# Two-slot buffer for gathered embedding rows, with gathers running a tile further ahead and the batch-tile loops unrolled

A Trainium2 kernel in raw Bass, reviewed for correctness before it was run.

## The reference

~~~python
import numpy as np
import jax
import jax.numpy as jnp
def _softmax(x, axis=-1):
    return jax.nn.softmax(x, axis=axis)
def _gelu(x):
    return jax.nn.gelu(x, approximate=True)
def _silu(x):
    return jax.nn.silu(x)
def _sigmoid(x):
    return jax.nn.sigmoid(x)
def _layernorm(x, axis=-1, eps=1e-05):
    m = jnp.mean(x, axis=axis, keepdims=True)
    v = jnp.var(x, axis=axis, keepdims=True)
    return (x - m) / jnp.sqrt(v + eps)
def _scatter_add(tgt, idx, src, axis=0):
    return tgt.at[idx].add(src)
def _segment_sum(src, seg, n):
    return jax.ops.segment_sum(src, seg, n)
kernel_name = 'mk_dlrm_tower_d1_rec_r8_7775a5'
def setup_inputs(seed: int=0):
    np.random.seed(seed)
    _w = jnp.asarray
    def _rec_inputs():
        import jax
        import jax.numpy as jnp
        _tk = jax.random.key(seed)
        ids = jnp.stack([jax.random.randint(jax.random.fold_in(_tk, 200 + f), (512,), 0, v, jnp.int32) for f, v in enumerate([125000, 12500, 12500, 12500, 1250, 1250, 1250, 1250, 1000, 12500, 1000, 1000, 1000, 1250, 12500, 1250, 1000, 1250, 1250, 12500, 12500, 12500, 1000, 1000, 1000, 1000])], axis=1)
        tbl_0 = 0.05 * jax.random.normal(jax.random.fold_in(_tk, 500 + 0), (125000, 128), jnp.float32)
        tbl_1 = 0.05 * jax.random.normal(jax.random.fold_in(_tk, 500 + 1), (12500, 128), jnp.float32)
        tbl_2 = 0.05 * jax.random.normal(jax.random.fold_in(_tk, 500 + 2), (12500, 128), jnp.float32)
        tbl_3 = 0.05 * jax.random.normal(jax.random.fold_in(_tk, 500 + 3), (12500, 128), jnp.float32)
        tbl_4 = 0.05 * jax.random.normal(jax.random.fold_in(_tk, 500 + 4), (1250, 128), jnp.float32)
        tbl_5 = 0.05 * jax.random.normal(jax.random.fold_in(_tk, 500 + 5), (1250, 128), jnp.float32)
        tbl_6 = 0.05 * jax.random.normal(jax.random.fold_in(_tk, 500 + 6), (1250, 128), jnp.float32)
        tbl_7 = 0.05 * jax.random.normal(jax.random.fold_in(_tk, 500 + 7), (1250, 128), jnp.float32)
        tbl_8 = 0.05 * jax.random.normal(jax.random.fold_in(_tk, 500 + 8), (1000, 128), jnp.float32)
        tbl_9 = 0.05 * jax.random.normal(jax.random.fold_in(_tk, 500 + 9), (12500, 128), jnp.float32)
        tbl_10 = 0.05 * jax.random.normal(jax.random.fold_in(_tk, 500 + 10), (1000, 128), jnp.float32)
        tbl_11 = 0.05 * jax.random.normal(jax.random.fold_in(_tk, 500 + 11), (1000, 128), jnp.float32)
        tbl_12 = 0.05 * jax.random.normal(jax.random.fold_in(_tk, 500 + 12), (1000, 128), jnp.float32)
        tbl_13 = 0.05 * jax.random.normal(jax.random.fold_in(_tk, 500 + 13), (1250, 128), jnp.float32)
        tbl_14 = 0.05 * jax.random.normal(jax.random.fold_in(_tk, 500 + 14), (12500, 128), jnp.float32)
        tbl_15 = 0.05 * jax.random.normal(jax.random.fold_in(_tk, 500 + 15), (1250, 128), jnp.float32)
        tbl_16 = 0.05 * jax.random.normal(jax.random.fold_in(_tk, 500 + 16), (1000, 128), jnp.float32)
        tbl_17 = 0.05 * jax.random.normal(jax.random.fold_in(_tk, 500 + 17), (1250, 128), jnp.float32)
        tbl_18 = 0.05 * jax.random.normal(jax.random.fold_in(_tk, 500 + 18), (1250, 128), jnp.float32)
        tbl_19 = 0.05 * jax.random.normal(jax.random.fold_in(_tk, 500 + 19), (12500, 128), jnp.float32)
        tbl_20 = 0.05 * jax.random.normal(jax.random.fold_in(_tk, 500 + 20), (12500, 128), jnp.float32)
        tbl_21 = 0.05 * jax.random.normal(jax.random.fold_in(_tk, 500 + 21), (12500, 128), jnp.float32)
        tbl_22 = 0.05 * jax.random.normal(jax.random.fold_in(_tk, 500 + 22), (1000, 128), jnp.float32)
        tbl_23 = 0.05 * jax.random.normal(jax.random.fold_in(_tk, 500 + 23), (1000, 128), jnp.float32)
        tbl_24 = 0.05 * jax.random.normal(jax.random.fold_in(_tk, 500 + 24), (1000, 128), jnp.float32)
        tbl_25 = 0.05 * jax.random.normal(jax.random.fold_in(_tk, 500 + 25), (1000, 128), jnp.float32)
        _rk = jax.random.fold_in(_tk, 7)
        r_dense_features = -0.000520686 + 1.00062 * jax.random.normal(jax.random.fold_in(_rk, 101), (512, 128), jnp.float32)
        W_top1 = 0.0405887 * jax.random.normal(jax.random.fold_in(_tk, 801), (607, 512), jnp.float32)
        W_top2 = 0.0441942 * jax.random.normal(jax.random.fold_in(_tk, 802), (512, 256), jnp.float32)
        W_top3 = 0.0625 * jax.random.normal(jax.random.fold_in(_tk, 803), (256, 1), jnp.float32)
        b_top1 = jnp.zeros((512,), jnp.float32)
        b_top2 = jnp.zeros((256,), jnp.float32)
        return (r_dense_features, ids, tbl_0, tbl_1, tbl_2, tbl_3, tbl_4, tbl_5, tbl_6, tbl_7, tbl_8, tbl_9, tbl_10, tbl_11, tbl_12, tbl_13, tbl_14, tbl_15, tbl_16, tbl_17, tbl_18, tbl_19, tbl_20, tbl_21, tbl_22, tbl_23, tbl_24, tbl_25, W_top1, b_top1, W_top2, b_top2, W_top3)
    r_dense_features, ids, tbl_0, tbl_1, tbl_2, tbl_3, tbl_4, tbl_5, tbl_6, tbl_7, tbl_8, tbl_9, tbl_10, tbl_11, tbl_12, tbl_13, tbl_14, tbl_15, tbl_16, tbl_17, tbl_18, tbl_19, tbl_20, tbl_21, tbl_22, tbl_23, tbl_24, tbl_25, W_top1, b_top1, W_top2, b_top2, W_top3 = _rec_inputs()
    def _L0_rec_setup():
        import jax, jax.numpy as jnp
        import numpy as np
        F = 26
        key = jax.random.key(seed)
        k1, k2 = jax.random.split(key)
        B, D = (2048, 128)
        dense_features = jax.random.normal(k1, (B, D), dtype=jnp.float32)
        sparse_features = jax.random.normal(k2, (B, F, D), dtype=jnp.float32)
        return {'dense_features': dense_features, 'sparse_features': sparse_features}
    _L0_rec_all = _L0_rec_setup()
    _L0_rec_in = {k: v for k, v in _L0_rec_all.items() if k in ()}
    del _L0_rec_all
    return {'r_dense_features': r_dense_features, 'ids': ids, 'tbl_0': tbl_0, 'tbl_1': tbl_1, 'tbl_2': tbl_2, 'tbl_3': tbl_3, 'tbl_4': tbl_4, 'tbl_5': tbl_5, 'tbl_6': tbl_6, 'tbl_7': tbl_7, 'tbl_8': tbl_8, 'tbl_9': tbl_9, 'tbl_10': tbl_10, 'tbl_11': tbl_11, 'tbl_12': tbl_12, 'tbl_13': tbl_13, 'tbl_14': tbl_14, 'tbl_15': tbl_15, 'tbl_16': tbl_16, 'tbl_17': tbl_17, 'tbl_18': tbl_18, 'tbl_19': tbl_19, 'tbl_20': tbl_20, 'tbl_21': tbl_21, 'tbl_22': tbl_22, 'tbl_23': tbl_23, 'tbl_24': tbl_24, 'tbl_25': tbl_25, 'W_top1': W_top1, 'b_top1': b_top1, 'W_top2': W_top2, 'b_top2': b_top2, 'W_top3': W_top3}
def reference(r_dense_features, ids, tbl_0, tbl_1, tbl_2, tbl_3, tbl_4, tbl_5, tbl_6, tbl_7, tbl_8, tbl_9, tbl_10, tbl_11, tbl_12, tbl_13, tbl_14, tbl_15, tbl_16, tbl_17, tbl_18, tbl_19, tbl_20, tbl_21, tbl_22, tbl_23, tbl_24, tbl_25, W_top1, b_top1, W_top2, b_top2, W_top3):
    import jax
    import jax.numpy as jnp
    def _L0_rec_ref(dense_features, sparse_features):
        import jax, jax.numpy as jnp
        import numpy as np
        F = 26
        B, D = dense_features.shape
        combined = jnp.concatenate((dense_features[:, None, :], sparse_features), axis=1)
        interactions = jnp.einsum('bfd,bgd->bfg', combined, combined)
        iu, ju = jnp.triu_indices(F + 1, k=1)
        interactions_flat = interactions[:, iu, ju]
        return jnp.concatenate((dense_features, interactions_flat), axis=1)
    e = jnp.stack([tbl_0[ids[:, 0]], tbl_1[ids[:, 1]], tbl_2[ids[:, 2]], tbl_3[ids[:, 3]], tbl_4[ids[:, 4]], tbl_5[ids[:, 5]], tbl_6[ids[:, 6]], tbl_7[ids[:, 7]], tbl_8[ids[:, 8]], tbl_9[ids[:, 9]], tbl_10[ids[:, 10]], tbl_11[ids[:, 11]], tbl_12[ids[:, 12]], tbl_13[ids[:, 13]], tbl_14[ids[:, 14]], tbl_15[ids[:, 15]], tbl_16[ids[:, 16]], tbl_17[ids[:, 17]], tbl_18[ids[:, 18]], tbl_19[ids[:, 19]], tbl_20[ids[:, 20]], tbl_21[ids[:, 21]], tbl_22[ids[:, 22]], tbl_23[ids[:, 23]], tbl_24[ids[:, 24]], tbl_25[ids[:, 25]]], axis=1)
    z = _L0_rec_ref(r_dense_features, e)
    z = z.reshape(z.shape[0], -1)
    h = jnp.concatenate([z, r_dense_features], axis=1)
    h = jnp.maximum(h @ W_top1 + b_top1, 0.0)
    h = jnp.maximum(h @ W_top2 + b_top2, 0.0)
    y = h @ W_top3
    return y
_drawn_inputs = setup_inputs
def setup_inputs(seed=0):
    import zlib
    import numpy as np
    out = dict(_drawn_inputs(seed))
    spreads = {'b_top1': (0.0, 0.1), 'b_top2': (0.0, 0.1)}
    factors = {}
    for name, (base, spread) in spreads.items():
        noise = np.random.default_rng([zlib.crc32(name.encode()), seed]).standard_normal(out[name].shape)
        drawn = base * np.exp(spread * noise) if base else spread * noise
        out[name] = jnp.asarray(drawn.astype(out[name].dtype))
    for name, factor in factors.items():
        out[name] = (out[name] * factor).astype(out[name].dtype)
    return out
~~~

## The kernel before

This version passed the check below.

~~~python
import concourse.bass as bass
from concourse import mybir
from contextlib import ExitStack
BATCH = 512
DIM = 128
TABLES = 26
FEATS = TABLES + 1
ROWS = 128
TILES = BATCH // ROWS
HID1, HID2 = 512, 256
PAIRS = FEATS * (FEATS - 1) // 2
TABLE_BUFS = 3
PICKED = [8, 10, 11, 12, 16, 22, 23]
PICKS = len(PICKED)
PICK_VOCAB = 1000
PICK_CHUNKS = 8
PICK_PARTS = PICK_VOCAB // PICK_CHUNKS
PIECES = 2
GATHERED = [i for i in range(TABLES) if i not in PICKED]
FIXED = 1 + PICKS
SLOTS = [0] + [i + 1 for i in PICKED] + [i + 1 for i in GATHERED]
RING = 4
GROUP_SIZES = [4, 3, 3, 3, 2, 2, 1, 1]
GROUPS = [range(sum(GROUP_SIZES[:g]), sum(GROUP_SIZES[:g + 1])) for g in range(len(GROUP_SIZES))]
BUNCH = 16
BUNCHES = ROWS // BUNCH
USES = len(GROUPS) + BUNCHES
assert sum(GROUP_SIZES) == len(GATHERED) and USES % RING == 0 and len(GROUPS) % RING == 0
WD_AT = 2
EARLY, LATE = range(0, 4), range(4, 8)
GROUPS_AFTER_PICK = [(), (0,), (1,), (2,), (3,4), (5,), (6, 7)]
SPAN = (FEATS - 1) // 2
ROUND_CHUNKS = 3
ROUND_COLS = FEATS // ROUND_CHUNKS
ROUND_ROWS = ROUND_COLS * SPAN
PITCH = FEATS + SPAN
assert FEATS % 2 and ROUND_CHUNKS * ROUND_COLS == FEATS
STAGE_PARTS = [(0, SPAN + 1, 0, SPAN, 0), (SPAN + 1, FEATS, 1, FEATS - 1, SPAN + 1), (0, SPAN, SPAN + 1, FEATS, FEATS)]
QUADS, QUAD = 4, 32
PAIR_ROWS = FEATS - 1
QUAD_CHUNKS = -(-PAIR_ROWS // QUADS)
H1_TILES = HID1 // 128
H2_TILES = HID2 // 128
def dlrm_tower(nc, dense_t, ids, ids_picked, tables, w_dense, w_round, w_quad, b1, w2, b2, w3, pairs_dram, out):
    fp32 = mybir.dt.float32
    fp32r = mybir.dt.float32r
    i32 = mybir.dt.int32
    ALU = mybir.AluOpType
    ACT = mybir.ActivationFunctionType
    ctx = ExitStack()
    with ctx:
        def sb(name, shape, dt=fp32):
            return ctx.enter_context(nc.sbuf_tensor(name, shape, dt))
        def bank(name):
            return ctx.enter_context(nc.psum_tensor(name, [128, 512], fp32))
        def sem(name):
            return ctx.enter_context(nc.semaphore(name))
        idx = sb("idx", [ROWS, TILES, TABLES], i32)
        emb = sb("emb", [ROWS, len(GATHERED), DIM])
        fixedT = sb("fixedT", [DIM, FIXED, BATCH])
        embT = sb("embT", [DIM, ROWS, FEATS])
        pick_ids = sb("pick_ids", [PICK_PARTS, PICKS, BATCH], i32)
        vocab = sb("vocab", [PICK_PARTS, PICK_CHUNKS])
        one_hot = [sb(f"one_hot{b}", [PICK_PARTS, PICK_CHUNKS, BATCH], fp32r) for b in range(2)]
        table = sb("table", [PICK_PARTS, TABLE_BUFS, PICK_CHUNKS * DIM])
        high = [sb(f"high{b}", [PICK_PARTS, PICK_CHUNKS * DIM], fp32r) for b in range(2)]
        low = [sb(f"low{b}", [PICK_PARTS, PICK_CHUNKS * DIM], fp32r) for b in range(2)]
        stage = sb("stage", [FEATS, FEATS, ROWS])
        z_round = sb("z_round", [ROUND_ROWS, TILES - 1, ROUND_CHUNKS, ROWS])
        z_quad = sb("z_quad", [128, QUAD_CHUNKS, ROWS])
        h1 = sb("h1", [128, H1_TILES, ROWS])
        h2 = sb("h2", [128, H2_TILES, ROWS])
        y = sb("y", [1, BATCH])
        wd_in2 = sb("wd_in2", [DIM, 2, HID1])
        wd_sb = sb("wd_sb", [DIM, HID1])
        w_round_sb = sb("w_round_sb", [ROUND_ROWS, ROUND_CHUNKS, HID1])
        w_quad_sb = sb("w_quad_sb", [128, QUAD_CHUNKS, HID1])
        w2_sb = sb("w2_sb", [128, H1_TILES, HID2])
        w3_sb = sb("w3_sb", [128, H2_TILES])
        b1_sb = sb("b1_sb", [128, H1_TILES])
        b2_sb = sb("b2_sb", [128, H2_TILES])
        ident = sb("ident", [128, 128])
        ring = [bank(f"ring{b}") for b in range(RING)]
        ps_h1 = [bank(f"ps_h1{b}") for b in range(2)]
        ps_h2 = [bank(f"ps_h2{m}") for m in range(H2_TILES)]
        ps_y = ps_h2[0][0:1, ROWS:2 * ROWS]
        ps_pick = ps_h2
        idx0_in = sem("idx0_in")
        idx_in = sem("idx_in")
        dense_in = sem("dense_in")
        pick_ids_in = [sem(f"pick_ids_in{i}") for i in range(PICKS)]
        table_in = [sem(f"table_in{i}") for i in range(PICKS)]
        gathered = [sem(f"gathered{g}") for g in range(len(GROUPS))]
        wd_in = sem("wd_in")
        w_round_in = sem("w_round_in")
        w_quad_in = sem("w_quad_in")
        w2_in = sem("w2_in")
        b1_in = sem("b1_in")
        b2_in = sem("b2_in")
        w3_in = sem("w3_in")
        ident_clear = sem("ident_clear")
        ident_ready = sem("ident_ready")
        vocab_ready = sem("vocab_ready")
        z_clear = sem("z_clear")
        wd_ready = sem("wd_ready")
        high_ready = sem("high_ready")
        low_ready = sem("low_ready")
        one_hot_ready = sem("one_hot_ready")
        picked = sem("picked")
        pick_out = sem("pick_out")
        pairs_out = sem("pairs_out")
        pairs_in = sem("pairs_in")
        fixed_placed = sem("fixed_placed")
        first_placed = sem("first_placed")
        filled = sem("filled")
        emptied = [sem(f"emptied{b}") for b in range(RING)]
        h1_sum = sem("h1_sum")
        h1_ready = [sem(f"h1_ready{b}") for b in range(2)]
        h2_sum = sem("h2_sum")
        h2_ready = [sem(f"h2_ready{k}") for k in range(H2_TILES)]
        y_sum = sem("y_sum")
        y_ready = sem("y_ready")
        out_done = sem("out_done")
        block = ctx.enter_context(nc.Block())
        def group_use(t, g):
            return t * USES + g
        def bunch_use(t, i):
            return t * USES + len(GROUPS) + i
        def copy_group(eng, copy, t, g):
            eng.wait_ge(filled, group_use(t, g) + 1)
            k = len(GROUPS[g])
            src = ring[g % RING][:, 0:k * ROWS].rearrange("p (f s) -> p s f", f=k)
            first = FIXED + GROUPS[g][0]
            copy(embT[:, :, first:first + k], src).then_inc(emptied[g % RING], 1)
        def stage_bunch(eng, copy, t, i):
            eng.wait_ge(filled, bunch_use(t, i) + 1)
            src = ring[i % RING][0:FEATS, 0:BUNCH * FEATS].rearrange("p (s g) -> p g s", g=FEATS)
            copy(stage[:, :, i * BUNCH:(i + 1) * BUNCH], src).then_inc(emptied[i % RING], 1)
        def place_bunch(eng, copy, i):
            eng.wait_ge(filled, bunch_use(TILES - 1, i) + 1)
            src = ring[i % RING][0:PAIR_ROWS, 0:BUNCH * FEATS].rearrange("p (s g) -> p g s", g=FEATS)
            for j in range(QUADS):
                cols = src[:, 1 + j::QUADS, :]
                last = copy(z_quad[QUAD * j:QUAD * j + PAIR_ROWS, 0:cols.shape[1], i * BUNCH:(i + 1) * BUNCH], cols)
            last.then_inc(emptied[i % RING], 1)
        @block.sync
        def _(sp):
            ids_v = ids.rearrange("(t p) f -> p t f", p=ROWS)
            sp.dma_start(idx[:, 0, :], ids_v[:, 0, :]).then_inc(idx0_in, 16)
            sp.dma_start(fixedT[:, 0, :], dense_t).then_inc(dense_in, 16)
            for i in range(1, PICKS):
                if i >= 2:
                    sp.wait_ge(high_ready, i - 1)
                if i >= TABLE_BUFS:
                    sp.wait_ge(low_ready, i - TABLE_BUFS + 1)
                if i == WD_AT:
                    sp.dma_start(idx[:, 1:TILES, :], ids_v[:, 1:TILES, :]).then_inc(idx_in, 16)
                    sp.dma_start(wd_in2[:, :, :], w_dense).then_inc(wd_in, 16)
                sp.dma_start(pick_ids[:, i, :], ids_picked[i:i + 1, :].to_broadcast([PICK_PARTS, BATCH])
                             ).then_inc(pick_ids_in[i], 16)
                sp.dma_start(table[:, i % TABLE_BUFS, :], tables[PICKED[i]].rearrange("(p c) d -> p (c d)", c=PICK_CHUNKS)
                             ).then_inc(table_in[i], 16)
            sp.wait_ge(high_ready, PICKS - 1)
            sp.dma_start(b1_sb[:, :], b1).then_inc(b1_in, 16)
            sp.dma_start(b2_sb[:, :], b2).then_inc(b2_in, 16)
            sp.dma_start(w3_sb[:, :], w3).then_inc(w3_in, 16)
            sp.dma_start(w_round_sb[:, :, :], w_round).then_inc(w_round_in, 16)
            sp.dma_start(w2_sb[:, :, :], w2.rearrange("(k p) n -> p k n", p=128)).then_inc(w2_in, 16)
            def turn_pairs(t):
                for b in range(RING):
                    sp.wait_ge(emptied[b], (t + 1) * (USES // RING))
                for f, f_end, g, g_end, row in STAGE_PARTS:
                    to = pairs_dram[t, 0:FEATS * PITCH, :].rearrange("(g f) s -> f g s", f=PITCH)
                    sp.dma_start(to[row:row + f_end - f, g:g_end, :], stage[f:f_end, g:g_end, :]).then_inc(pairs_out, 16)
                sp.wait_ge(pairs_out, (t + 1) * (16 * len(STAGE_PARTS)))
                turned = pairs_dram[t, :, :].rearrange("(g r) s -> g r s", r=PITCH + 1)
                if t:
                    sp.wait_ge(pairs_in, t * (16 * ROUND_CHUNKS))
                for c in range(ROUND_CHUNKS):
                    sp.dma_start(z_round[:, t, c, :], turned[c * ROUND_COLS:(c + 1) * ROUND_COLS, 1:SPAN + 1, :]
                                 ).then_inc(pairs_in, 16)
            turn_pairs(0)
            sp.dma_start(w_quad_sb[:, :, :], w_quad).then_inc(w_quad_in, 16)
            for t in range(1, TILES - 1):
                turn_pairs(t)
            sp.wait_ge(y_ready, TILES)
            sp.dma_start(out.rearrange("b o -> o b"), y[:, :]).then_inc(out_done, 16)
            sp.wait_ge(out_done, 16)
        @block.gpsimd
        def _(pool):
            nc.gpsimd.memset(ident[:, :], 0.0).then_inc(ident_clear, 1)
            nc.gpsimd.iota(vocab[:, :], [[1, PICK_CHUNKS]], base=0, channel_multiplier=PICK_CHUNKS,
                           allow_small_or_imprecise_dtypes=True).then_inc(vocab_ready, 1)
            pool.wait_ge(ident_clear, 1)
            nc.gpsimd.affine_select(out=ident[:, :], in_=ident[:, :], compare_op=ALU.not_equal, fill=1.0,
                                    base=0, pattern=[[-1, 128]], channel_multiplier=1).then_inc(ident_ready, 1)
            nc.gpsimd.memset(z_quad[:, :, :], 0.0).then_inc(z_clear, 1)
            pool.wait_ge(idx0_in, 16)
            for t in range(TILES):
                if t == 1:
                    pool.wait_ge(idx_in, 16)
                for g, feats in enumerate(GROUPS):
                    if t:
                        pool.wait_ge(filled, group_use(t - 1, g) + 1)
                    for k in feats:
                        i = GATHERED[k]
                        pool.indirect_dma_start(emb[:, k, :], None, tables[i],
                                                bass.IndirectOffsetOnAxis(idx[:, t, i:i + 1], 0)
                                                ).then_inc(gathered[g], 16)
        @block.tensor
        def _(pe):
            def transpose_group(t, g):
                if not (isinstance(t, int) and t == 0):
                    pe.wait_ge(gathered[g], (t + 1) * (16 * len(GROUPS[g])))
                    pe.wait_ge(emptied[g % RING], t * (USES // RING) + g // RING)
                else:
                    pe.wait_ge(gathered[g], 16 * len(GROUPS[g]))
                    if g >= RING:
                        pe.wait_ge(emptied[g % RING], g // RING)
                for n, k in enumerate(GROUPS[g]):
                    last = nc.tensor.transpose(ring[g % RING][:, n * ROWS:(n + 1) * ROWS], emb[:, k, :], ident[:, :])
                last.then_inc(filled, 1)
            def pick_table(i):
                pe.wait_ge(high_ready, i + 1)
                if i >= 2:
                    pe.wait_ge(pick_out, i - 1)
                for n, part in enumerate((high[i % 2], low[i % 2])):
                    if n:
                        pe.wait_ge(low_ready, i + 1)
                    for c in range(PICK_CHUNKS):
                        if n == 0:
                            pe.wait_ge(one_hot_ready, i * PICK_CHUNKS + c + 1)
                        last = nc.tensor.matmul(ps_pick[i % 2][:, :], part[:, c * DIM:(c + 1) * DIM],
                                                one_hot[i % 2][:, c, :], start=(c == 0 and n == 0),
                                                stop=(c == PICK_CHUNKS - 1 and n == 1))
                last.then_inc(picked, 1)
            def pair_products(t):
                pe.wait_ge(fixed_placed, t + 1)
                pe.wait_ge(first_placed, 1)
                for b in range(RING):
                    pe.wait_ge(emptied[b], bunch_use(t, b) // RING if isinstance(t, int)
                               else t * (USES // RING) + len(GROUPS) // RING)
                for i in range(BUNCHES):
                    if i >= RING:
                        pe.wait_ge(emptied[i % RING], t * (USES // RING) + (len(GROUPS) + i) // RING)
                    for n in range(BUNCH):
                        s = i * BUNCH + n
                        last = nc.tensor.matmul(ring[i % RING][0:FEATS, n * FEATS:(n + 1) * FEATS],
                                                embT[:, s, :], embT[:, s, :], start=True, stop=True)
                    last.then_inc(filled, 1)
            def h1_out(n):
                return ps_h1[n // 2][:, (n % 2) * ROWS:(n % 2 + 1) * ROWS]
            def layer1(t):
                pe.wait_ge(wd_ready, 1)
                pe.wait_ge(w_round_in, 16)
                for n in range(H1_TILES):
                    nc.tensor.matmul(h1_out(n), wd_sb[:, n * 128:(n + 1) * 128], fixedT[:, 0, bass.ds(t * ROWS, ROWS)],
                                     start=(n % 2 == 0), stop=False, skip_group_check=True)
                    if n == 0:
                        pe.wait_ge(pairs_in, (t + 1) * (16 * ROUND_CHUNKS))
                    for c in range(ROUND_CHUNKS):
                        last = nc.tensor.matmul(h1_out(n), w_round_sb[:, c, n * 128:(n + 1) * 128],
                                                z_round[:, t, c, :], start=False,
                                                stop=(c == ROUND_CHUNKS - 1), skip_group_check=True)
                    if n % 2:
                        last.then_inc(h1_sum, 1)
            def last_layer1_dense():
                for n in range(H1_TILES):
                    nc.tensor.matmul(h1_out(n), wd_sb[:, n * 128:(n + 1) * 128], fixedT[:, 0, (TILES - 1) * ROWS:],
                                     start=(n % 2 == 0), stop=False, skip_group_check=True)
            def last_layer1_pairs():
                pe.wait_ge(w_quad_in, 16)
                for b in range(RING):
                    pe.wait_ge(emptied[b], TILES * (USES // RING))
                for n in range(H1_TILES):
                    for q in range(QUAD_CHUNKS):
                        last = nc.tensor.matmul(h1_out(n), w_quad_sb[:, q, n * 128:(n + 1) * 128], z_quad[:, q, :],
                                                start=False, stop=(q == QUAD_CHUNKS - 1), skip_group_check=True)
                    if n % 2:
                        last.then_inc(h1_sum, 1)
            def layer2(t):
                pe.wait_ge(w2_in, 16)
                for b in range(2):
                    pe.wait_ge(h1_ready[b], t + 1)
                    for m in range(H2_TILES):
                        for k in (2 * b, 2 * b + 1):
                            last = nc.tensor.matmul(ps_h2[m][:, 0:ROWS], w2_sb[:, k, m * 128:(m + 1) * 128],
                                                    h1[:, k, :], start=(k == 0), stop=(k == H1_TILES - 1))
                        if b:
                            last.then_inc(h2_sum, 1)
            def layer3(t):
                pe.wait_ge(w3_in, 16)
                for k in range(H2_TILES):
                    pe.wait_ge(h2_ready[k], t + 1)
                    last = nc.tensor.matmul(ps_y, w3_sb[:, k:k + 1], h2[:, k, :],
                                            start=(k == 0), stop=(k == H2_TILES - 1))
                last.then_inc(y_sum, 1)
            pe.wait_ge(ident_ready, 1)
            for i in range(PICKS):
                pick_table(i)
                for g in GROUPS_AFTER_PICK[i]:
                    transpose_group(0, g)
            pair_products(0)
            for g in EARLY:
                transpose_group(1, g)
            with pe.Fori(1, TILES - 1) as t:
                for g in LATE:
                    transpose_group(t, g)
                pair_products(t)
                for g in EARLY[:1]:
                    transpose_group(t + 1, g)
                layer1(t - 1)
                for g in EARLY[1:2]:
                    transpose_group(t + 1, g)
                layer2(t - 1)
                for g in EARLY[2:]:
                    transpose_group(t + 1, g)
                layer3(t - 1)
            t = TILES - 1
            layer1(t - 1)
            transpose_group(t, LATE[0])
            layer2(t - 1)
            transpose_group(t, LATE[1])
            layer3(t - 1)
            last_layer1_dense()
            transpose_group(t, LATE[2])
            transpose_group(t, LATE[3])
            pair_products(t)
            last_layer1_pairs()
            layer2(t)
            layer3(t)
        @block.vector
        def _(dve):
            dve.wait_ge(vocab_ready, 1)
            for i in range(PICKS):
                if i == WD_AT + 1:
                    dve.wait_ge(wd_in, 16)
                    nc.vector.tensor_tensor(wd_sb[:, :], wd_in2[:, 0, :], wd_in2[:, 1, :],
                                            ALU.add).then_inc(wd_ready, 1)
                dve.wait_ge(pick_ids_in[i], 16)
                if i >= 2:
                    dve.wait_ge(picked, i - 1)
                for c in range(PICK_CHUNKS):
                    nc.vector.tensor_scalar(one_hot[i % 2][:, c, :], pick_ids[:, i, :], vocab[:, c:c + 1], None,
                                            ALU.is_equal).then_inc(one_hot_ready, 1)
                dve.wait_ge(high_ready, i + 1)
                nc.vector.tensor_tensor(low[i % 2][:, :], table[:, i % TABLE_BUFS, :], high[i % 2][:, :].bitcast(fp32),
                                        ALU.subtract).then_inc(low_ready, 1)
            dve.wait_ge(b1_in, 16)
            dve.wait_ge(b2_in, 16)
            def activate_h1(t):
                dve.wait_ge(h1_sum, t * 2 + 1)
                for n in (0, 1):
                    last = nc.vector.tensor_scalar(h1[:, n, :], ps_h1[0][:, n * ROWS:(n + 1) * ROWS],
                                                   b1_sb[:, n:n + 1], 0.0, ALU.add, ALU.max)
                last.then_inc(h1_ready[0], 1)
            def activate_h2(t):
                dve.wait_ge(h2_sum, t * H2_TILES + 1)
                nc.vector.tensor_scalar(h2[:, 0, :], ps_h2[0][:, 0:ROWS], b2_sb[:, 0:1], 0.0,
                                        ALU.add, ALU.max).then_inc(h2_ready[0], 1)
            def keep_y(t):
                dve.wait_ge(y_sum, t + 1)
                to = y[:, bass.ds(t * ROWS, ROWS)]
                nc.vector.tensor_copy(to, ps_y).then_inc(y_ready, 1)
            def stage_bunches(t):
                for i in range(0, BUNCHES, 2):
                    stage_bunch(dve, nc.vector.tensor_copy, t, i)
            def group(t, g):
                copy_group(dve, nc.vector.tensor_copy, t, g)
            stage_bunches(0)
            for g in EARLY[0::2]:
                group(1, g)
            with dve.Fori(1, TILES - 1) as t:
                for g in LATE[0::2]:
                    group(t, g)
                dve.wait_ge(pairs_out, t * (16 * len(STAGE_PARTS)))
                stage_bunches(t)
                group(t + 1, EARLY[0])
                activate_h1(t - 1)
                activate_h2(t - 1)
                group(t + 1, EARLY[2])
                keep_y(t - 1)
            t = TILES - 1
            activate_h1(t - 1)
            group(t, LATE[0])
            activate_h2(t - 1)
            keep_y(t - 1)
            group(t, LATE[2])
            dve.wait_ge(z_clear, 1)
            for i in range(0, BUNCHES, 2):
                place_bunch(dve, nc.vector.tensor_copy, i)
            activate_h1(t)
            activate_h2(t)
            keep_y(t)
        @block.scalar
        def _(act):
            act.dma_start(pick_ids[:, 0, :], ids_picked[0:1, :].to_broadcast([PICK_PARTS, BATCH])
                          ).then_inc(pick_ids_in[0], 16)
            act.dma_start(table[:, 0, :], tables[PICKED[0]].rearrange("(p c) d -> p (c d)", c=PICK_CHUNKS)
                          ).then_inc(table_in[0], 16)
            def copy_pick(i):
                act.wait_ge(picked, i + 1)
                nc.scalar.copy(fixedT[:, 1 + i, :], ps_pick[i % 2][:, :]).then_inc(pick_out, 1)
            for i in range(PICKS):
                act.wait_ge(table_in[i], 16)
                if i >= 2:
                    act.wait_ge(picked, i - 1)
                nc.scalar.copy(high[i % 2][:, :], table[:, i % TABLE_BUFS, :]).then_inc(high_ready, 1)
                if i >= 1:
                    copy_pick(i - 1)
                    for g in GROUPS_AFTER_PICK[i - 1]:
                        copy_group(act, nc.scalar.copy, 0, g)
            act.wait_ge(pick_out, PICKS - 1)
            act.wait_ge(dense_in, 16)
            nc.scalar.copy(embT[:, :, 0:PICKS], fixedT[:, 0:PICKS, 0:ROWS].rearrange("p f s -> p s f")
                           ).then_inc(first_placed, 1)
            act.wait_ge(picked, PICKS)
            nc.scalar.copy(embT[:, :, PICKS], ps_pick[(PICKS - 1) % 2][:, 0:ROWS]).then_inc(fixed_placed, 1)
            for g in GROUPS_AFTER_PICK[PICKS - 1]:
                copy_group(act, nc.scalar.copy, 0, g)
            copy_pick(PICKS - 1)
            act.wait_ge(pick_out, PICKS)
            act.wait_ge(b1_in, 16)
            act.wait_ge(b2_in, 16)
            def activate_h1(t):
                act.wait_ge(h1_sum, t * 2 + 2)
                for n in (2, 3):
                    last = nc.scalar.activation(h1[:, n, :], ps_h1[1][:, (n - 2) * ROWS:(n - 1) * ROWS],
                                                ACT.Relu, bias=b1_sb[:, n:n + 1])
                last.then_inc(h1_ready[1], 1)
            def activate_h2(t):
                act.wait_ge(h2_sum, t * H2_TILES + 2)
                nc.scalar.activation(h2[:, 1, :], ps_h2[1][:, 0:ROWS], ACT.Relu,
                                     bias=b2_sb[:, 1:2]).then_inc(h2_ready[1], 1)
            def stage_bunches(t):
                for i in range(1, BUNCHES, 2):
                    stage_bunch(act, nc.scalar.copy, t, i)
            def group(t, g):
                copy_group(act, nc.scalar.copy, t, g)
            def place_fixed(t):
                act.wait_ge(filled, group_use(t, 0) + 1)
                nc.scalar.copy(embT[:, :, 0:FIXED],
                               fixedT[:, :, bass.ds(t * ROWS, ROWS)].rearrange("p f s -> p s f")
                               ).then_inc(fixed_placed, 1)
            stage_bunches(0)
            place_fixed(1)
            for g in EARLY[1::2]:
                group(1, g)
            with act.Fori(1, TILES - 1) as t:
                for g in LATE[1::2]:
                    group(t, g)
                act.wait_ge(pairs_out, t * (16 * len(STAGE_PARTS)))
                stage_bunches(t)
                place_fixed(t + 1)
                activate_h1(t - 1)
                group(t + 1, EARLY[1])
                activate_h2(t - 1)
                group(t + 1, EARLY[3])
            t = TILES - 1
            activate_h1(t - 1)
            group(t, LATE[1])
            activate_h2(t - 1)
            group(t, LATE[3])
            act.wait_ge(z_clear, 1)
            for i in range(1, BUNCHES, 2):
                place_bunch(act, nc.scalar.copy, i)
            activate_h1(t)
            activate_h2(t)
def lay_out(inputs):
    import numpy as np
    arrays = {"dense_t": np.asarray(inputs["r_dense_features"]).T, "ids": inputs["ids"]}
    arrays["ids_picked"] = np.asarray(inputs["ids"])[:, PICKED].T
    for i in range(TABLES):
        arrays[f"tbl_{i}"] = inputs[f"tbl_{i}"]
    w1 = np.asarray(inputs["W_top1"])
    arrays["w_dense"] = np.stack([w1[:DIM], w1[DIM + PAIRS:]], axis=1)
    w_round = np.zeros((ROUND_ROWS, ROUND_CHUNKS, HID1), w1.dtype)
    w_quad = np.zeros((128, QUAD_CHUNKS, HID1), w1.dtype)
    row = DIM
    for a in range(FEATS):
        for b in range(a + 1, FEATS):
            f, g = sorted((SLOTS.index(a), SLOTS.index(b)))
            q, j = divmod(g - 1, QUADS)
            w_quad[QUAD * j + f, q] = w1[row]
            d = g - f
            if d > SPAN:
                f, d = g, FEATS - d
            w_round[f % ROUND_COLS * SPAN + d - 1, f // ROUND_COLS] = w1[row]
            row += 1
    arrays["w_round"] = w_round
    arrays["w_quad"] = w_quad
    arrays["b1"] = np.asarray(inputs["b_top1"]).reshape(H1_TILES, 128).T
    arrays["w2"] = inputs["W_top2"]
    arrays["b2"] = np.asarray(inputs["b_top2"]).reshape(H2_TILES, 128).T
    arrays["w3"] = np.asarray(inputs["W_top3"]).reshape(H2_TILES, 128).T
    return {name: np.ascontiguousarray(a) for name, a in arrays.items()}
def kernel(**inputs):
    import concourse.bacc as _bacc
    from concourse import mybir as _mybir
    from concourse.bass_utils import run_bass_kernel_spmd as _run
    nc = _bacc.Bacc("TRN2", target_bir_lowering=False, num_devices=1)
    arrays = lay_out(inputs)
    ap = {name: nc.dram_tensor(f"in_{name}", a.shape, _mybir.dt.from_np(a.dtype), kind="ExternalInput").ap()
          for name, a in arrays.items()}
    out = nc.dram_tensor("out_y", (BATCH, 1), _mybir.dt.float32, kind="ExternalOutput").ap()
    pairs_dram = nc.dram_tensor("pairs_dram", (TILES - 1, FEATS * (PITCH + 1), ROWS), _mybir.dt.float32,
                                kind="Internal").ap()
    dlrm_tower(nc, ap["dense_t"], ap["ids"], ap["ids_picked"], [ap[f"tbl_{i}"] for i in range(TABLES)],
               ap["w_dense"], ap["w_round"], ap["w_quad"], ap["b1"], ap["w2"], ap["b2"], ap["w3"], pairs_dram, out)
    r = _run(nc, [{f"in_{name}": a for name, a in arrays.items()}], core_ids=[0])
    return r.results[0]["out_y"]
~~~

## The change

The gathered embedding rows get a second slot, so the gathers of a batch tile can be issued while the previous tile's rows are still waiting for their transposes. Tile t writes and reads slot `t % 2`, and a gather waits only for the transposes of tile t - 2, which last used that slot. The three `Fori` loops on the tensor, vector and scalar engines become Python loops, so that the slot index is a constant. The aim is to hide gather latency behind the previous tile's work.

~~~diff
--- before.py
+++ after.py
@@ -55,9 +55,9 @@
             return ctx.enter_context(nc.psum_tensor(name, [128, 512], fp32))
         def sem(name):
             return ctx.enter_context(nc.semaphore(name))
         idx = sb("idx", [ROWS, TILES, TABLES], i32)
-        emb = sb("emb", [ROWS, len(GATHERED), DIM])
+        emb = sb("emb", [ROWS, 2, len(GATHERED), DIM])
         fixedT = sb("fixedT", [DIM, FIXED, BATCH])
         embT = sb("embT", [DIM, ROWS, FEATS])
         pick_ids = sb("pick_ids", [PICK_PARTS, PICKS, BATCH], i32)
         vocab = sb("vocab", [PICK_PARTS, PICK_CHUNKS])
@@ -199,13 +199,13 @@
             for t in range(TILES):
                 if t == 1:
                     pool.wait_ge(idx_in, 16)
                 for g, feats in enumerate(GROUPS):
-                    if t:
-                        pool.wait_ge(filled, group_use(t - 1, g) + 1)
+                    if t >= 2:
+                        pool.wait_ge(filled, group_use(t - 2, g) + 1)
                     for k in feats:
                         i = GATHERED[k]
-                        pool.indirect_dma_start(emb[:, k, :], None, tables[i],
+                        pool.indirect_dma_start(emb[:, t % 2, k, :], None, tables[i],
                                                 bass.IndirectOffsetOnAxis(idx[:, t, i:i + 1], 0)
                                                 ).then_inc(gathered[g], 16)
         @block.tensor
         def _(pe):
@@ -217,9 +217,9 @@
                     pe.wait_ge(gathered[g], 16 * len(GROUPS[g]))
                     if g >= RING:
                         pe.wait_ge(emptied[g % RING], g // RING)
                 for n, k in enumerate(GROUPS[g]):
-                    last = nc.tensor.transpose(ring[g % RING][:, n * ROWS:(n + 1) * ROWS], emb[:, k, :], ident[:, :])
+                    last = nc.tensor.transpose(ring[g % RING][:, n * ROWS:(n + 1) * ROWS], emb[:, t % 2, k, :], ident[:, :])
                 last.then_inc(filled, 1)
             def pick_table(i):
                 pe.wait_ge(high_ready, i + 1)
                 if i >= 2:
@@ -302,9 +302,9 @@
                     transpose_group(0, g)
             pair_products(0)
             for g in EARLY:
                 transpose_group(1, g)
-            with pe.Fori(1, TILES - 1) as t:
+            for t in range(1, TILES - 1):
                 for g in LATE:
                     transpose_group(t, g)
                 pair_products(t)
                 for g in EARLY[:1]:
@@ -369,9 +369,9 @@
                 copy_group(dve, nc.vector.tensor_copy, t, g)
             stage_bunches(0)
             for g in EARLY[0::2]:
                 group(1, g)
-            with dve.Fori(1, TILES - 1) as t:
+            for t in range(1, TILES - 1):
                 for g in LATE[0::2]:
                     group(t, g)
                 dve.wait_ge(pairs_out, t * (16 * len(STAGE_PARTS)))
                 stage_bunches(t)
@@ -445,9 +445,9 @@
             stage_bunches(0)
             place_fixed(1)
             for g in EARLY[1::2]:
                 group(1, g)
-            with act.Fori(1, TILES - 1) as t:
+            for t in range(1, TILES - 1):
                 for g in LATE[1::2]:
                     group(t, g)
                 act.wait_ge(pairs_out, t * (16 * len(STAGE_PARTS)))
                 stage_bunches(t)
~~~

## The check

The check is the build for the chip, then a run in the instruction-level simulator with its race detector on. The run must end, and the outputs must be finite and agree with the reference within bounds. The ways it can end:

A. it passes
B. a data race: two accesses to the same memory (SBUF, PSUM or DRAM) that nothing orders, a PSUM bank conflict among them
C. a semaphore race: a wait that different increments can meet, or an increment or clear that is not ordered with a wait and can change what the wait sees
D. deadlock or hang: instructions wait on each other for ever, whether the build finds the cycle, the simulator stops, or the run times out
E. NaN or inf turns up in an output or on the way
F. wrong values: finite, but they differ from the reference by more than the check allows
G. a read of memory that was never written or still holds another tile's data, or an access out of bounds
H. the build refuses the kernel: no space, an operand or instruction that the hardware rules do not allow, or a check of the builder such as low-precision accumulation
I. the chip stops the program with an error

## The review, before the run

**`emb` data.** The gather of tile t writes `emb[:, t % 2, k, :]` and `transpose_group(t, g)` reads the same slot. Reuse is guarded by `pool.wait_ge(filled, group_use(t - 2, g) + 1)`. `filled` is raised only by PE, in the order groups 0..7 then bunches 0..7 of each tile. The value `(t-2)*16 + g + 1` therefore means that group g of tile t-2 has been transposed. The overwrite is safe.

**`gathered[g]`.** This is where the old wait did a second job. Tile t's gathers were not issued until tile t-1's group had been transposed. PE's wait on `gathered[g]` had therefore passed before any later increment of that semaphore could start.

Now tiles 0 and 1 have no `filled` wait at all. Only `idx_in` stands between them, and SP raises it through a DMA gated on `high_ready`, which has no link to the gathers.

For group 0, four gathers of tile 0 and four of tile 1 can be in flight together, all with `.then_inc(gathered[g], 16)`. PE waits `gathered[0] >= 16 * 4 = 64` for tile 0, while up to 128 increments may be pending. A gather runs on several DMA engines that finish independently. Some of tile 1's increments can stand in for missing ones of tile 0, for example 60 + 4.

Later tiles do not repair this. Tile 2's gather waits for `group_use(0, g) + 1`, which proves tile 0's wait has passed but says nothing of tile 1's wait for `2 * 16 * len`. Tile 3 has the same relation to tile 2. Group 7 has one gather per tile and still has two in flight on one semaphore.

Issuing all gathers from the Pool queue does not close this. The Trainium skill's DMA page ("DMA: Bandwidth & Descriptors") says that two DMAs in flight on one semaphore can satisfy a wait early, and asks for one semaphore per in-flight slot. The kernel follows that elsewhere: `pick_ids_in` and `table_in` are lists. `turn_pairs` also has `sp.wait_ge(pairs_in, t * (16 * ROUND_CHUNKS))` although its `z_round` destinations are disjoint. That wait has no data purpose; it only keeps two tiles off one semaphore.

**Unrolled loops.** The wait values match the symbolic form. For t=1, `bunch_use(1, b) // RING` is 6 for b = 0..3, equal to `t * 4 + 2`. `bass.ds(t * ROWS, ROWS)` already took an integer t in the tail. `emptied`, `h1_sum`, `h2_sum` and `y_sum` counts are unchanged.

**Deadlock.** Pool waits became weaker. Tile 2's group 0 needs `filled >= 1`, which among the gathers needs only tile 0's. No cycle appears.

**Space.** `emb` grows from 9728 to 19456 bytes per partition. The total is about 184,400 bytes, below the roughly 208 KiB usable. PSUM stays at eight banks and no semaphore is added.

**Indices.** `idx[:, 1:TILES]` is awaited before tile 1's gathers. `emb[:, t % 2, k, :]` is `[128, 128]` on both sides. Both slots are written before they are read, if the gather wait is sound.

**Other races.** `embT`, `stage`, `z_quad` and the ring banks keep their orderings; none of them relied on the gather's wait.

**Numerics.** No arithmetic changed.

The least trusted place is `gathered[g]` shared by two tiles. In the run itself, tile 0's increments may well arrive first and the values come out right. The race detector should nevertheless object, because tile 1's increments are not ordered with tile 0's wait. A report as a data race on `emb` is possible but less direct.

Chances: A 9%, B 5%, C 81%, D 1%, E 0.5%, F 1%, G 1%, H 1%, I 0.5%.

Forecast: C

## The result

The version failed with a semaphore race.

~~~text
SemaphoreRace: PE (I-433) waits for semaphore $117 gathered0 >= 64, which can be met by Pool (I-134) (incremented it to 16), Pool (I-137) (incremented it to 32), Pool (I-140) (incremented it to 48), Pool (I-143) (incremented it to 64) and also by Pool (I-192) (incremented it to 80), Pool (I-195) (incremented it to 96), Pool (I-198) (incremented it to 112), Pool (I-201) (incremented it to 128): on hardware the wait may pass after either.
~~~

## The repair

A later version passed the same check. Against the failing version:

~~~diff
--- before.py
+++ after.py
@@ -90,7 +90,7 @@
         dense_in = sem("dense_in")
         pick_ids_in = [sem(f"pick_ids_in{i}") for i in range(PICKS)]
         table_in = [sem(f"table_in{i}") for i in range(PICKS)]
-        gathered = [sem(f"gathered{g}") for g in range(len(GROUPS))]
+        gathered = [[sem(f"gathered{b}_{g}") for g in range(len(GROUPS))] for b in range(2)]
         wd_in = sem("wd_in")
         w_round_in = sem("w_round_in")
         w_quad_in = sem("w_quad_in")
@@ -206,17 +206,13 @@
                         i = GATHERED[k]
                         pool.indirect_dma_start(emb[:, t % 2, k, :], None, tables[i],
                                                 bass.IndirectOffsetOnAxis(idx[:, t, i:i + 1], 0)
-                                                ).then_inc(gathered[g], 16)
+                                                ).then_inc(gathered[t % 2][g], 16)
         @block.tensor
         def _(pe):
             def transpose_group(t, g):
-                if not (isinstance(t, int) and t == 0):
-                    pe.wait_ge(gathered[g], (t + 1) * (16 * len(GROUPS[g])))
+                pe.wait_ge(gathered[t % 2][g], (t // 2 + 1) * (16 * len(GROUPS[g])))
+                if t or g >= RING:
                     pe.wait_ge(emptied[g % RING], t * (USES // RING) + g // RING)
-                else:
-                    pe.wait_ge(gathered[g], 16 * len(GROUPS[g]))
-                    if g >= RING:
-                        pe.wait_ge(emptied[g % RING], g // RING)
                 for n, k in enumerate(GROUPS[g]):
                     last = nc.tensor.transpose(ring[g % RING][:, n * ROWS:(n + 1) * ROWS], emb[:, t % 2, k, :], ident[:, :])
                 last.then_inc(filled, 1)
~~~

## Why

The failing version lets two batch tiles have gathers in flight on one semaphore. Every gather raises the same counter for its group, whichever tile it serves, with `.then_inc(gathered[g], 16)`. PE tells the tiles apart only by a running total: `16 * len(GROUPS[g])` for tile 0 and `(t + 1) * (16 * len(GROUPS[g]))` for later tiles.

A total of this kind identifies a tile only if tile t's increments cannot begin before tile t-1's wait has passed or before all of tile t-1's increments have landed. In the version before, the wait on `filled` at `group_use(t - 1, g) + 1` gave that order. PE raises `filled` after the transposes of group g, and those come after its wait on `gathered[g]`. The line therefore protected the single `emb` slot and also kept the tiles apart on the semaphore.

The change weakens that line to `if t >= 2:` with `group_use(t - 2, g) + 1`. This is right for the data, since slot `t % 2` was last used by tile t-2. But the only wait Pool now has between tile 0's gathers and tile 1's is on `idx_in`, which is raised by a load on the SP queue and has no link to PE's waits on the gathers.

The message follows by counting. `GROUP_SIZES[0]` is 4, so tile 0's four gathers of group 0 take `gathered0` to 16, 32, 48 and 64. Tile 1's four take it on to 80, 96, 112 and 128. Tile 0's wait is for 64, and nothing orders it before tile 1's increments. The tool lists exactly these two sets of four Pool instructions as able to meet `>= 64`.

The same reasoning applies to the other groups, and to tile 2 against tile 1 and tile 3 against tile 2. The report names one wait only, so those cases rest on reading the code.

In the repair, three things do the work. The declaration becomes `gathered = [[sem(f"gathered{b}_{g}") for g in range(len(GROUPS))] for b in range(2)]`. The gather increments `gathered[t % 2][g]`. PE waits on `gathered[t % 2][g]` for `(t // 2 + 1) * (16 * len(GROUPS[g]))`. For group 0 this is 64 for tiles 0 and 1, and 128 for tiles 2 and 3.

Only tiles t-2 and t now share a semaphore, and Pool's `group_use(t - 2, g) + 1` wait, left as it was, is just what orders them. Tile t's increments cannot be issued until PE has passed tile t-2's wait. This is a cure: with 64 increments expected from tile 0's gathers of group 0 and no others possible before that wait has passed, 64 means that all four have landed. The extra gather lead and the second `emb` slot stay.

The rewritten condition `if t or g >= RING:` has nothing to do with the fault. It gives the same `emptied` waits as the two branches it replaces, since for tile 0 the expression `t * (USES // RING) + g // RING` reduces to `g // RING`. The unrolled loops, which the repair keeps, are not the cause either.

Putting back the `t - 1` wait should also remove the race, at the price of the lead the change was made for (not run). What is not settled is whether the failing version would have given wrong numbers in the simulator, and whether the change gains time.

## On a chip

It would be a real hazard on a chip: a wait for 64 could pass while one of tile 0's gathers still had data outstanding, and the transposes could then read rows of `emb` that had not landed and give wrong values without an error. This rests on the Trainium skill's DMA page ("DMA: Bandwidth & Descriptors"), which says that two DMAs in flight on one semaphore can fill each other's count and reports stale data observed on trn2. How often it would strike this kernel is not shown.

## The review in hindsight

The review was right and named the exact wait, with 64 expected and up to 128 increments pending. The deciding step was to ask what the old `filled` wait had guaranteed besides the reuse of the slot: "This is where the old wait did a second job." It had first closed the data question, that slot `t % 2` is free once tile t-2's group is transposed, and did not let that answer stand for the semaphore as well.

It then checked whether anything else ordered tile 1's gathers after tile 0's wait. It followed `idx_in` back to the SP queue and found no link. It also saw that the `t - 2` wait leaves each later tile overlapping its predecessor. The choice of C over B was sound too: the detector named the ambiguous wait, not the bytes of `emb`. No real flaw showed in the steps that led to the forecast.

## What to carry to other kernels

When a buffer gets a second slot and the producer's wait moves back by one use, look at the completion semaphore as well as the bytes. The old wait may also have been what kept two rounds of increments apart on one counter. One remedy is to give each slot its own semaphore and count that slot's uses; then check that the wait protecting the slot can pass only after the consumer's wait on that semaphore has passed, so that it also orders the increments. For each wait on a running total, list every increment that can be pending when it is tested; if a later round's is among them and is not ordered after all the increments that the wait counts, the total does not identify the round.
